# A change to a kernel

A Trainium2 kernel in raw Bass. Each change is traced through the code before it is run; then its result is given, and at the end why.

## The inputs

From the reference program:

~~~python
kernel_name = 'mk_perceiver_d1_seqx_r2_9c17eb'
~~~

The reference program's inputs, by name, type and shape:

~~~text
x: float32 [4, 128, 512]
ctx_1024: float32 [4, 2048, 512]
fside_1x1xSxS2_0: float32 [1, 1, 128, 2048]
L0_xattn_Wq: float32 [512, 512]
L0_xattn_Wk: float32 [512, 512]
L0_xattn_Wv: float32 [512, 512]
L0_xattn_Wo: float32 [512, 512]
L0_attn_lower_bound: float32 [512]
L0_attn_attn_norm_w: float32 [512]
L0_attn_w_i: float32 [512, 512]
L0_attn_w_f: float32 [512, 512]
L0_attn_w_g: float32 [512, 512]
L0_attn_g_norm_w: float32 [512]
L0_attn_w_o: float32 [512, 512]
L0_attn_mlp_norm_w: float32 [512]
L0_attn_w_gate: float32 [2816, 512]
L0_attn_w_down: float32 [512, 1408]
L0_ffn_Wr: float32 [512, 8]
L0_ffn_br: float32 [8]
L0_ffn_W1: float32 [8, 512, 2048]
L0_ffn_b1: float32 [8, 2048]
L0_ffn_W2: float32 [8, 2048, 512]
L0_ffn_b2: float32 [8, 512]
~~~

## The kernel

This version passes the check below. Parts that the changes do not touch are left out, as marked.

~~~python
from contextlib import ExitStack
import concourse.bass as bass
from concourse import mybir
F32 = mybir.dt.float32
F32R = mybir.dt.float32r
BF16 = mybir.dt.bfloat16
I32 = mybir.dt.int32
U32 = mybir.dt.uint32
ALU = mybir.AluOpType
ACT = mybir.ActivationFunctionType
AX = mybir.AxisListType
P = 128
B = 4
D = 512
DT = D // P
KEYS = 2048
# ... lines 17 to 19 left out
QUADS = B * DT
CHUNK = 512
# ... lines 22 to 25 left out
CHUNKS = KEYS // CHUNK
BANK = 512
EXPERTS = 8
# ... lines 29 to 35 left out
MATS = ("i", "f", "g", "o", "gate", "down")
COLS = {"i": DT * D, "f": DT * D, "g": DT * D, "o": DT * D, "gate": DT * 2 * INNER, "down": IT * D}
FIRST = {mat: sum(COLS[m] for m in MATS[:i]) for i, mat in enumerate(MATS)}
TERN_COLS = sum(COLS.values())
BLOCKS = P // DH
RANGES = P // DH
KK = CHUNK // P
STAGES = QUADS // 2
HALF = D // 2
PARTS_OF_VISIT = 4
# ... lines 46 to 51 left out
PIECE = 1024
TERNARY = [(mat, k, 2, 0, D) for mat in MATS[0:4] for k in range(0, DT, 2)]
TERNARY += [("gate", k, 1, lo, min(PIECE, 2 * INNER - lo)) for k in range(DT) for lo in range(0, 2 * INNER, PIECE)]
TERNARY += [("down", k, min(2, IT - k), 0, D) for k in range(0, IT, 2)]
MEAN_AT = (len(TERNARY) + 1) // 2
SCALE_AT = [s for s in range(MEAN_AT + 1, QUADS * BLOCKS)
# ... lines 58 to 63 stand in the diff
    held, used, buffer_of, fresh, freed_by = [None] * BUFFERS, [None] * BUFFERS, [], [], {}
    for i, one in enumerate(chunk):
# ... lines 66 to 71 left out
        at = held.index(one)
# ... lines 73 to 79 left out
        self.sem, self.by, self.turn = sem, by, 0
        self.keys = [key if isinstance(key, tuple) else (key,) for key in keys]
        self.value = {key: (i + 1) * by for i, key in enumerate(self.keys)}
    def at(self, *key):
        return self.sem, self.value[key]
    def made(self, *key):
        assert self.keys[self.turn] == key, (self.keys[self.turn], key)
        self.turn += 1
        return self.sem, self.by
# ... lines 89 to 91 left out
    def made(self):
        self.count += 1
        return self.sem, 1
# ... lines 95 to 98 left out
        self.banks, self.turn, self.of = banks, first, {}
        self.freed = {w: None for w in banks}
    def take(self, use, freed):
        w = self.banks[self.turn % len(self.banks)]
        self.turn += 1
        return w, self.hold(w, use, freed)
    def restart(self):
        self.turn = 0
    def hold(self, w, use, freed):
        before, self.freed[w], self.of[use] = self.freed[w], freed, w
        return before
def perceiver_block(nc, a, out):
    with ExitStack() as life:
        def sb(name, shape, dt, stack=life):
            return stack.enter_context(nc.sbuf_tensor(name, shape, dt))
        def sem(name):
            return life.enter_context(nc.semaphore(name))
        def events(name, keys, by=1):
            return Events(sem(name), list(keys), by)
        psum = life.enter_context(nc.psum_tensor("psum", [P, 8, BANK], F32))
        ident = sb("ident", [P, P], F32)
# ... lines 120 to 122 left out
        x1 = sb("x1", [P, B, D], F32)
        stats = sb("stats", [P, B, 6], F32)
        meanvar = sb("meanvar", [P, B, 2], F32)
        ones = sb("ones", [P, P], F32)
        wmean = sb("wmean", [P, 2, len(MATS)], F32)
# ... lines 128 to 133 stand in the diff
            assert len(names) <= COLUMNS
            return col[:, names[name], :]
        region_w, region_f, region_r = ExitStack(), ExitStack(), ExitStack()
        keys_and_values = sb("keys_and_values", [P, 2, 2, 2 * KEYS], F32, region_w)
        ternary = sb("ternary", [P, TERN_COLS], BF16, region_f)
# ... lines 139 to 157 left out
        bias_ranges = sb("bias_ranges", [P, RANGES, BANK], F32, region_q)
        region_q.close()
# ... lines 160 to 167 stand in the diff
        sums = sb("sums", [P, 2, BLOCKS, QUAD], F32, region_r)
        fold = sb("fold", [P, RANGES, DH], F32, region_r)
# ... lines 170 to 173 left out
        ternary_dram = nc.dram_tensor("ternary_weights", (P, TERN_COLS), BF16, kind="Internal").ap()
        attended = nc.dram_tensor("attended", (D, B * P), F32, kind="Internal").ap()
        rows = lambda w: w.rearrange("(k p) n -> p k n", p=P)
# ... lines 177 to 180 left out
        quads, turns = range(QUADS), range(QUADS * BLOCKS)
        LAST_TURN = turns[-1]
# ... lines 183 to 190 left out
        x_loaded = events("x_loaded", ["first", "again"], 16)
        ctx_in = [events(f"ctx{i}_in", [v for v in FRESH[1:] if BUFFER_OF[v] == i], 16) for i in range(BUFFERS)]
# ... lines 193 to 199 stand in the diff
        first_ctx_high = events("first_ctx_high", range(DT))
# ... lines 201 to 209 left out
        keys_projected, keys_copied = events("keys_projected", key_order), events("keys_copied", key_order)
# ... lines 211 to 221 left out
        multiplied, sums_folded, weighted = (events(name, quads) for name in ("multiplied", "sums_folded", "weighted"))
# ... lines 223 to 226 left out
        wo_done, x1_added = events("wo_done", range(B)), events("x1_added", range(B))
        scores, work = Ring((0, 1, 2, 3)), Ring((4, 5, 6))
# ... lines 229 to 244 left out
        def key_bank(h, c, m):
            use = ("keys", h, c, m)
            return work.of[use] if use in work.of else scores.of[use]
        def highs_after(i, r):
# ... lines 249 to 254 stand in the diff
        def turned_at(s):
# ... lines 256 to 262 left out
        wo_at = {}
        def tensor_attention(pe):
            def project_keys(h, c, m, ks):
                i = VISITS.index(("keys", h, c))
                if ks[0] == 0:
                    w, free = work.take(("keys", h, c, m), keys_copied.at(h, c, m))
# ... lines 269 to 300 left out
            def project_part(i, r):
                kind, h, c = VISITS[i]
                if kind == "keys":
                    project_keys(h, c, r // 2, range(r % 2 * 2, r % 2 * 2 + 2))
                else:
                    project_values(h, c, r)
# ... lines 307 to 329 left out
            def turn_x():
                for t in range(B):
                    w = (t + 1) % QUAD
                    free = scores.hold(w, ("x", t), parts_split.at("x", t))
                    pe.wait_ge(*row_normed.at(0, t))
                    if free:
                        pe.wait_ge(*free)
                    for k in range(DT):
                        mm = pe.transpose(psum[:, w, k * P:(k + 1) * P], x_in[:, t, k * P:(k + 1) * P], ident[:, :])
                    mm.then_inc(*x_turned.made(t))
# ... lines 340 to 381 left out
            def multiply_quad(n):
                h, m = divmod(n, 2)
                pe.wait_ge(*transposed.at(BLOCKS * n + BLOCKS - 1))
                if m == 0:
                    pe.wait_ge(*values_copied.at(h, 0, 1))
                pe.wait_ge(*least_made.at(min(BLOCKS * n + BLOCKS, LAST_TURN)))
                for kb in range(KTILES):
                    for j in range(QUAD):
                        columns = slice(m * P + j * DH, m * P + (j + 1) * DH)
                        mm = pe.matmul(quad_out[j * DH:(j + 1) * DH, :], v(h, kb)[:, columns],
                                       probT[:, j * KTILES + kb, :, :], start=(kb == 0), stop=(kb == KTILES - 1),
                                       tile_position=(0, j * DH))
                mm.then_inc(*multiplied.made(n))
            def fold_sums(n):
                for block in range(BLOCKS):
                    for j in range(QUAD):
                        mm = pe.matmul(sums_out[j * DH:(j + 1) * DH, block * DH:(block + 1) * DH],
                                       sums[:, n % 2, block, j:j + 1].broadcast_to([P, DH]), fold[:, 0, :], start=True,
                                       stop=True, tile_position=(0, j * DH))
                mm.then_inc(*sums_folded.made(n))
            def join_sums():
                pe.wait_ge(*weights_summed.at(len(TERNARY) - 1))
                pe.matmul(mean_out, ones[:, :], wsum[:, :], start=True, stop=True).then_inc(*sums_joined.made("all"))
# ... lines 405 to 431 stand in the diff
                spread_top(s)
                for i, r in parts[turned_at(s):]:
                    project_part(i, r)
                n = quad_weighed_in(s)
# ... lines 436 to 442 stand in the diff
                dve.wait_ge(*ctx_high.at(i))
# ... lines 444 to 484 left out
            def transpose_turn(s):
                n, block = divmod(s, BLOCKS)
                dve.wait_ge(*raised.at(s))
                if block == 0 and n:
                    dve.wait_ge(*multiplied.at(n - 1))
                dve.transpose(probT[:, :, block, :],
                              places_of(s).rearrange("p j (k r) -> p (j k) r", r=DH)).then_inc(*transposed.made(s))
# ... lines 492 to 497 left out
            def join_ranges(s):
                dve.wait_ge(*top_spread.at(s))
                dve.tensor_reduce(shift[:, s % 2, :], top_out.rearrange("p a j -> p j a"), AX.X,
                                  ALU.min).then_inc(*least_made.made(s))
            def invert_sums(n):
                dve.wait_ge(*sums_folded.at(n))
                dve.reciprocal(inverse[:, :], sums_out).then_inc(*own.made())
            def finish(n):
# ... lines 506 to 512 stand in the diff
                dve.wait_ge(*raw_in[u % 2].at(u))
                dve.tensor_reduce(wsum[:, u:u + 1], piece_place(u), AX.X, ALU.add,
                                  apply_absolute_value=True).then_inc(*weights_summed.made(u))
            def find_means():
                dve.wait_ge(*sums_joined.at("all"))
# ... lines 518 to 531 left out
            def scale_weights(p):
# ... lines 533 to 535 left out
                dve.tensor_scalar(place, place, wmean[:, 1, mat:mat + 1], ROUND_MAGIC, ALU.mult,
                                  ALU.add).then_inc(*scaled.made(p))
# ... lines 538 to 540 left out
            def add_attention(b):
# ... lines 542 to 548 stand in the diff
            for a_ in range(RANGES):
# ... lines 550 to 562 left out
            split_query_weights()
# ... lines 564 to 570 stand in the diff
                    finish(n)
# ... lines 572 to 577 stand in the diff
                for u in pieces_summed_in(s):
                    sum_weights(u)
                if s == MEAN_AT:
# ... lines 581 to 587 stand in the diff
                act.wait_ge(*ctx_in[buffer].at(i))
                act.copy(ctx_part[:, buffer, 0, :, :], ctx_raw[:, buffer, 1, :, :]).then_inc(*ctx_high.made(i))
            def copy_keys(h, c, m):
                if h >= 2 and (c, m) == (0, 0):
                    act.wait_ge(*scored.at(BLOCKS * 2 * (h - 1) - 1, QUAD - 1))
                act.wait_ge(*keys_projected.at(h, c, m))
# ... lines 594 to 632 left out
            def make_ternary(p):
# ... lines 634 to 637 left out
                act.activation(ternary_piece[:, 0:k_count * count], piece_place(len(TERNARY) + p), ACT.Identity,
                               bias=magic[:, 1:2], scale=1.0).then_inc(*made_ternary.made(p))
# ... lines 640 to 653 left out
            act.wait_ge(*wv_in.at("all"))
            act.copy(wv_hi[:, :, :], wv_sb[:, :, :]).then_inc(*slice_high.made("wv"))
            scale_queries()
# ... lines 657 to 663 stand in the diff
                for i, r in parts_of(s)[turned_at(s):]:
# ... lines 665 to 670 stand in the diff
            pool.wait_ge(*own.last())
            pool.affine_select(out=ident[:, :], in_=ident[:, :], compare_op=ALU.not_equal, fill=1.0, base=0,
                               pattern=[[-1, P]], channel_multiplier=1).then_inc(*constants.made("ident"))
            pool.wait_ge(*constants.at("ident"))
# ... lines 675 to 701 left out
        def sync_attention(sp):
# ... lines 703 to 714 left out
            def load_piece(u):
                p = u % len(TERNARY)
                mat, k, k_count, lo, count = TERNARY[p]
# ... lines 718 to 721 left out
                sp.dma_start(piece_place(u).rearrange("p (k n) -> p k n", k=k_count),
                             rows(a[f"w_{mat}_t"])[:, k:k + k_count, lo:lo + count]).then_inc(*raw_in[u % 2].made(u))
            def store_piece(p):
                mat, k, k_count, lo, count = TERNARY[p]
                width = 2 * INNER if mat == "gate" else D
                first = FIRST[mat] + k * width + lo
# ... lines 728 to 733 stand in the diff
                    *slice_in[k].made("ctx"))
            sp.dma_start(x_in[:, :, :], a["x"].rearrange("b s d -> s b d")).then_inc(*x_loaded.made("first"))
            load_ctx(1)
            sp.dma_start(wq_sb[:, :, :], rows(a["wq"])).then_inc(*wq_in.made("all"))
            load_ctx(2)
            sp.dma_start(biasmap[:, :], a["bias"]).then_inc(*bias_in.made("all"))
# ... lines 740 to 749 left out
            for s in turns:
# ... lines 751 to 757 left out
                for i, r in parts_of(s):
                    for fresh in FRESH:
                        if r == PARTS_OF_VISIT - 1 and FREED_BY[fresh] == i:
                            load_ctx(fresh)
# ... lines 762 to 773 stand in the diff
        step_row = sb("step_row", [P, B * P], F32, region_2)
        sb("rest_of_keys", [P, 320], F32, region_2)
# ... lines 776 to 789 stand in the diff
# ... lines 790 to 802 left out
        before = sb("before", [P, P], BF16, region_2)
# ... lines 804 to 811 left out
        GROUPS = ((0, BANK), (BANK, BANK), (2 * BANK, INNER - 2 * BANK))
# ... lines 813 to 826 left out
        region_xm = ExitStack()
        xmT = sb("xmT", [P, DT, B * P], F32, region_xm)
# ... lines 829 to 835 stand in the diff
        SQUARED = (("a", 0), ("a", 1), ("a", 2), ("state", 0), ("a", 3), ("o", 0), ("state", 1), ("o", 1),
                   ("residual", 0), ("m", 0), ("state", 2), ("o", 2), ("residual", 1), ("m", 1), ("state", 3), ("o", 3),
# ... lines 838 to 858 left out
        spread_ready, row_turned, row_copied = (events(name, tokens) for name in
                                                ("spread_ready", "row_turned", "row_copied"))
# ... lines 861 to 868 left out
        g_done, g_swished, g_gained = (events(name, tokens) for name in ("g_done", "g_swished", "g_gained"))
        o_done, o_added, residual, x1_joined = (events(name, tokens) for name in
# ... lines 871 to 878 left out
        eight = Ring(tuple(range(8)))
        last = QUADS - 1
# ... lines 881 to 886 left out
        def quantised(key, b):
# ... lines 888 to 895 stand in the diff
                    free = (ring.freed[w] if w in ring.banks else weighted.at(last),)
                for one in free:
                    pe.wait_ge(*one)
                return w
# ... lines 900 to 902 left out
            def turn_whole(key, b):
                w = take((key, b), whole_copied.at(key, b))
                keep_busy(w, FILL.get((key, b), 0))
                pe.wait_ge(*rounded.at(key, b))
                for k in range(DT):
                    mm = pe.transpose(psum[:, w, k * P:(k + 1) * P], rows_f[:, b, k * P:(k + 1) * P], ident[:, :])
                mm.then_inc(*whole_turned.made(key, b))
            def turn_quantum(b):
                pe.wait_ge(*spread_ready.at(b))
                w = take(("row", b), row_copied.at(b))
                pe.transpose(psum[:, w, 0:P], spread[:, b, :], ident[:, :]).then_inc(*row_turned.made(b))
# ... lines 914 to 932 left out
            def turn_state(b):
                w = take(("state", b), gated_rows.at(b))
                keep_busy(w, FILL.get(("state", b), 0))
                pe.wait_ge(*scanned.at(b))
                for c in range(DT):
                    mm = pe.transpose(psum[:, w, c * P:(c + 1) * P], scan[:, 2, b, c * P:(c + 1) * P], ident[:, :])
                mm.then_inc(*state_turned.made(b))
            def multiply_output(b):
                w = take(("o_product", b), o_added.at(b))
                keep_busy(w, FILL.get(("o_product", b), 0))
# ... lines 943 to 947 left out
            def multiply_up(b, i):
                lo, count = GROUPS[i]
# ... lines 950 to 985 left out
            def route(b):
# ... lines 987 to 991 left out
                for k in range(DT):
# ... lines 993 to 1017 stand in the diff
            turn_state(1)
            turn_whole("o", 0)
# ... lines 1020 to 1069 left out
            turn_x2(2)
# ... lines 1071 to 1080 stand in the diff
                dve.tensor_scalar(wmean[:, 0, :], wmean[:, 0, :], 1.0 / 127.0, None,
                                  ALU.mult).then_inc(*centred.made("prepared"))
# ... lines 1083 to 1094 stand in the diff
                dve.tensor_reduce(scalars(key + "_peak")[:, b:b + 1], quantised(key, b), AX.X, ALU.max,
                                  apply_absolute_value=True).then_inc(*peaked.made(key, b))
            def factor(key, b):
                one = slice(b, b + 1)
                quantum, scaling, root = (scalars(key + part)[:, one] for part in ("_quantum", "_factor", "_rn"))
                dve.wait_ge(*quantum_ready.at(key, b))
                dve.reciprocal(scaling, quantum).then_inc(*own.made())
                dve.wait_ge(*own.last())
                dve.tensor_scalar(scaling, scaling, root, 127.0, ALU.mult, ALU.mult).then_inc(*factored.made(key, b))
            def scale(mat, b):
# ... lines 1105 to 1108 left out
                dve.scalar_tensor_tensor(
# ... lines 1110 to 1112 left out
                    ALU.mult).then_inc(*fi_scaled.made(mat, b))
            def recur(b):
                dve.wait_ge(*bounded.at(b))
                dve.wait_ge(*fi_shaped.at("i", b))
                dve.scalar_tensor_tensor(scan[:, 0, b, :], scan[:, 1, b, :], 1.0, scan[:, 0, b, :], ALU.subtract,
                                         ALU.mult, reverse0=True).then_inc(*own.made())
                dve.wait_ge(*own.last())
                for c in range(DT):
                    span = slice(c * P, (c + 1) * P)
                    scanning = dve.tensor_tensor_scan(scan[:, 2, b, span], scan[:, 1, b, span], scan[:, 0, b, span],
                                                      0.0, ALU.mult, ALU.add)
                scanning.then_inc(*scanned.made(b))
            def gate_state(b):
                dve.wait_ge(*squared.at("state", b))
                dve.wait_ge(*g_gained.at(b))
                dve.tensor_tensor(rows_f[:, b, :], psum[:, eight.of["state", b], :], gate_rows[:, b, :],
                                  ALU.mult).then_inc(*gated_rows.made(b))
# ... lines 1130 to 1137 stand in the diff
                dve.wait_ge(*up_swished.at(b, i))
                dve.scalar_tensor_tensor(part, psum[:, eight.of["up", b, i], 0:count], tok[:, 2, b:b + 1], part,
                                         ALU.mult, ALU.mult).then_inc(*up_gated_v.made(b, i))
# ... lines 1141 to 1161 left out
            def best_of(b):
                dve.wait_ge(*logits_done.at(b))
                dve.tensor_tensor(logits[:, b, :], psum[:, eight.of["logits", b], 0:EXPERTS], br[:, :],
                                  ALU.add).then_inc(*logits_ready.made(b))
                dve.wait_ge(*logits_ready.at(b))
# ... lines 1167 to 1194 stand in the diff
            measure_x1(3)
# ... lines 1196 to 1261 left out
            measure_x2(3)
# ... lines 1263 to 1269 stand in the diff
                    act.wait_ge(squared.sem, squared.turn)
                act.activation(junk[:, 0:src.shape[-1]], src, ACT.Square,
                               accum_out=scalars(column)[:, b:b + 1]).then_inc(*squared.made(key, b))
            def square_centred(b):
                square("a", b, centred.at(b), rows_f[:, b, :], "a_rn")
            def square_state(b):
                square("state", b, state_turned.at(b), psum[:, eight.of["state", b], :], "state")
# ... lines 1277 to 1283 stand in the diff
                act.wait_ge(*up_gated_g.at(b))
                square("z", b, up_gated_v.at(b, len(GROUPS) - 1), z[:, b, :], "z_rn")
            def round_rows(key, b):
                act.wait_ge(*factored.at(key, b))
                act.activation(quantised(key, b), quantised(key, b), ACT.Identity, bias=magic[:, 0:1],
                               scale=scalars(key + "_factor")[:, b:b + 1]).then_inc(*rounded.made(key, b))
# ... lines 1290 to 1300 stand in the diff
                act.wait_ge(*fi_scaled.at("f", b))
                act.activation(scan[:, 1, b, :], scan[:, 1, b, :], ACT.Tanh, scale=0.5).then_inc(
                    *fi_shaped.made("f", b))
            def swish_input(b):
                act.wait_ge(*fi_scaled.at("i", b))
                act.activation(scan[:, 0, b, :], scan[:, 0, b, :], ACT.Silu).then_inc(*fi_shaped.made("i", b))
# ... lines 1307 to 1310 left out
            def swish_up(b, i):
                lo, count = GROUPS[i]
# ... lines 1313 to 1315 left out
            def copy_up(b):
# ... lines 1317 to 1321 left out
                act.activation(up[:, :], psum[:, eight.of["up", b, SHARED], :], ACT.Copy,
                               scale=tok[:, 2, b:b + 1]).then_inc(*up_copied.made(b))
            def copy_z(b, k):
                act.wait_ge(*z_turned.at(b, k))
                act.activation(z_place(b, k), z_bank(b, k), ACT.Identity, bias=magic[:, 1:2],
# ... lines 1327 to 1362 stand in the diff
            keep_residual(3)
# ... lines 1364 to 1437 left out
        def gpsimd_recurrence(pool):
# ... lines 1439 to 1476 left out
                pool.tensor_scalar(scalars("minus_mean")[:, b:b + 1], meanvar[:, b, 0:1], rstd, -1.0, ALU.mult,
                                   ALU.mult).then_inc(*row_rooted.made(1, b))
# ... lines 1479 to 1492 left out
            def bound(b):
                pool.wait_ge(*fi_shaped.at("f", b))
                for c in range(DT):
                    span = scan[:, 1, b, c * P:(c + 1) * P]
# ... lines 1497 to 1499 left out
            def gain_gate(b):
                pool.wait_ge(*g_swished.at(b))
                pool.tensor_tensor(gate_rows[:, b, :], gate_rows[:, b, :], gains[:, 1, :],
# ... lines 1503 to 1513 stand in the diff
                pool.wait_ge(*up_swished.at(b, SHARED))
                pool.wait_ge(*up_copied.at(b))
                pool.tensor_tensor(part, part, up[:, :], ALU.mult).then_inc(*up_gated_g.made(b))
# ... lines 1517 to 1522 left out
            def router_constants():
# ... lines 1524 to 1536 left out
                pool.affine_select(out=before[:, :], in_=onesb[:, :], compare_op=ALU.is_gt, fill=0.0, base=0,
# ... lines 1538 to 1543 stand in the diff
            quantum("a", 0)
# ... lines 1545 to 1596 left out
# ... lines 1597 to 1609 stand in the diff
# ... lines 1610 to 1617 left out
# ... lines 1618 to 1644 stand in the diff
# ... lines 1645 to 1663 left out
        gate = sb("gate", [P, B, EXPERTS], F32)
# ... lines 1665 to 1684 left out
        JOBS = [(r, 0, width) for r, width in enumerate(WIDTHS)]
# ... lines 1686 to 2289 left out
        def _(engine):
            tail = vector_attention(engine)
            vector_recurrence(engine, *tail)
# ... lines 2293 to 2300 stand in the diff
            gpsimd_attention(engine)
# ... lines 2302 to 2333 left out
~~~

## The check

Each version is built for the chip and then run in the instruction-level simulator with its race detector on. The run must end, and the outputs must be finite and agree with the reference within bounds. A version can fail by a data race, a semaphore race, a deadlock, NaN or inf, wrong values, a read of memory that it has not written, or a refusal by the build. The simulator fills memory that was never written with NaN and refuses most reads of bytes that still belong to an earlier tile.

## Change 1, to the kernel above

~~~diff
--- before.py
+++ after.py
@@ -58,6 +58,7 @@
             if s < 4 * BLOCKS or s // BLOCKS % DT < DT - 1 and s % BLOCKS != 1][:len(TERNARY)]
 TOP_AT = (3, 3, 3, 3)
 BUFFERS = 3
+EARLY_TURN, EARLY_BATCHES = 59, 3
 HIGH_AT = 2
 def place_visits():
     chunk = [(h // 2, c) for kind, h, c in VISITS]
@@ -128,6 +129,8 @@
         COLUMNS = 23
         col = sb("col", [P, COLUMNS + 2, B], F32)
         minus_half, magic = (col[:, COLUMNS + i, :] for i in range(2))
+        tok = sb("tok", [P, 4, B], F32)
+        lower = sb("lower", [P, 2, DT], F32)
         names = {}
         def scalars(name):
             names.setdefault(name, len(names))
@@ -160,8 +163,12 @@
         prob = sb("prob", [P, 2, QUAD, BANK], F32, region_r)
         probT = sb("probT", [P, QUAD * KTILES, BLOCKS, DH], F32, region_r)
         q_all = sb("q_all", [P, DT, B * P], F32, region_r)
-        raw_piece = sb("raw_piece", [P, 2, PIECE], F32, region_r)
-        ternary_piece = sb("ternary_piece", [P, PIECE], BF16, region_r)
+        region_p = ExitStack()
+        raw_piece = sb("raw_piece", [P, 2, PIECE], F32, region_p)
+        ternary_piece = sb("ternary_piece", [P, PIECE], BF16, region_p)
+        region_p.close()
+        wo_sb = sb("wo_sb", [P, DT, D], F32, region_r)
+        spread = sb("spread", [P, B, P], F32, region_r)
         top = sb("top", [P, 2, QUAD], F32, region_r)
         masked = sb("masked", [P, 2, RANGES, QUAD], F32, region_r)
         shift = sb("shift", [P, 2, QUAD], F32, region_r)
@@ -193,7 +200,7 @@
         raw_in = [events(f"raw_weights{i}_in", range(i, 2 * len(TERNARY), 2), 16) for i in range(2)]
         ternary_stored = events("ternary_stored", range(len(TERNARY)), 16)
         attended_stored = events("attended_stored", quads[:-1], 16)
-        attended_in = events("attended_in", ["wo", "before", "all"], 16)
+        attended_in = events("attended_in", ["wo", *range(B)], 16)
         ternary_in = events("ternary_in", ["recurrence"], 16)
         parts_split = events("parts_split", [*(("x", t) for t in range(B)), "wq"])
         slice_high = events("slice_high", [*(("wk", k) for k in range(DT)), "wq", "wv"])
@@ -249,6 +256,10 @@
             return [fresh for fresh in FRESH if FREED_BY[fresh] == i - 1 and r == HIGH_AT]
         def quad_weighed_in(s):
             return s // BLOCKS - 1 if s % BLOCKS == 0 and s >= BLOCKS else None
+        def attended_of(b):
+            return rows_f[:, b, :].rearrange("p (g t) -> p g t", g=DT)
+        def bank_of(*use):
+            return (work if use in work.of else eight).of[use]
         def piece_place(u):
             mat, k, k_count, lo, count = TERNARY[u % len(TERNARY)]
             return raw_piece[:, u % 2, 0:k_count * count]
@@ -405,27 +416,19 @@
             def add_attention(b, w):
                 wo_at[b] = w
                 if b == 0:
-                    pe.wait_ge(*attended_in.at("before"))
+                    pe.wait_ge(*attended_in.at(B - 2))
                 if b == B - 1:
-                    pe.wait_ge(*attended_in.at("all"))
+                    pe.wait_ge(*attended_in.at(B - 1))
                     pe.wait_ge(*weighted.at(QUADS - 1))
                 for g in range(DT):
-                    mm = pe.matmul(psum[:, w, :], attended_sb[:, g, b * P:(b + 1) * P], wo_sb[:, g, :],
+                    mm = pe.matmul(psum[:, w, :], attended_of(b)[:, g, :], wo_sb[:, g, :],
                                    start=(g == 0), stop=(g == DT - 1))
                 mm.then_inc(*wo_done.made(b))
             def add_attention_early(b):
-                pe.wait_ge(*scores.hold(b, ("wo", b), x1_added.at(b)))
-                add_attention(b, b)
-            project_first_keys()
-            turn_x()
-            for r in range(PARTS_OF_VISIT):
-                project_part(1, r)
-            project_queries()
-            for i in (2, 3):
-                for r in range(PARTS_OF_VISIT):
-                    project_part(i, r)
-            for s in turns:
-                score(s)
+                w, free = work.take(("wo", b), x1_added.at(b))
+                pe.wait_ge(*free)
+                add_attention(b, w)
+            def rest_of_turn(s):
                 parts = parts_of(s)
                 for i, r in parts[:turned_at(s)]:
                     project_part(i, r)
@@ -436,7 +439,18 @@
                 if n is not None:
                     multiply_quad(n)
                     fold_sums(n)
-            return multiply_quad, fold_sums, add_attention, add_attention_early
+            project_first_keys()
+            turn_x()
+            for r in range(PARTS_OF_VISIT):
+                project_part(1, r)
+            project_queries()
+            for i in (2, 3):
+                for r in range(PARTS_OF_VISIT):
+                    project_part(i, r)
+            for s in turns[:EARLY_TURN]:
+                score(s)
+                rest_of_turn(s)
+            return score, rest_of_turn, multiply_quad, fold_sums, add_attention, add_attention_early
         def vector_attention(dve):
             own = vector_own
             def low_of_ctx(i):
@@ -506,7 +520,7 @@
                 dve.wait_ge(*own.last())
                 if n >= 1:
                     dve.wait_ge(*attended_stored.at(n - 1))
-                last = attended_sb[:, DT - 1, (B - 1) * P:B * P]
+                last = attended_of(B - 1)[:, DT - 1, :]
                 dve.tensor_tensor(oT[:, :] if n < QUADS - 1 else last, quad_out, inverse[:, :],
                                   ALU.mult).then_inc(*weighted.made(n))
             def sum_weights(u):
@@ -542,7 +556,7 @@
                 if b == 0:
                     dve.wait_ge(*x_loaded.at("again"))
                 dve.wait_ge(*wo_done.at(b))
-                dve.tensor_tensor(x1[:, b, :], psum[:, wo_at[b], :], resid[:, b, :],
+                dve.tensor_tensor(x_kept[:, b, :], psum[:, wo_at[b], :], x_kept[:, b, :],
                                   ALU.add).then_inc(*x1_added.made(b))
             dve.wait_ge(*constants.at("ident"))
             dve.tensor_reduce(own_range, ident[:, :].rearrange("p (a q) -> p a q", a=RANGES), AX.X, ALU.add)
@@ -564,7 +578,7 @@
             low_of_ctx(2)
             low_of_ctx(3)
             split_value_weights()
-            for s in turns:
+            def begin_turn(s):
                 n = quad_weighed_in(s - 1)
                 if n is not None:
                     invert_sums(n)
@@ -572,6 +586,8 @@
                 for j in range(QUAD):
                     add_bias(s, j)
                 mask_top(s)
+            for s in turns[:EARLY_TURN]:
+                begin_turn(s)
                 if s:
                     transpose_turn(s - 1)
                 join_ranges(s)
@@ -581,7 +597,7 @@
                     find_means()
                 if piece_scaled_in(s) is not None:
                     scale_weights(piece_scaled_in(s))
-            return transpose_turn, invert_sums, finish, add_attention
+            return begin_turn, join_ranges, transpose_turn, invert_sums, finish, add_attention
         def scalar_attention(act):
             def high_of_ctx(i):
                 buffer = BUFFER_OF[i]
@@ -657,7 +673,7 @@
             for i in (2, 3):
                 for r in range(PARTS_OF_VISIT):
                     copy_unit(i, r)
-            for s in turns:
+            def turn(s):
                 for i, r in parts_of(s)[:turned_at(s)]:
                     copy_unit(i, r)
                 raise_turn(s)
@@ -665,6 +681,9 @@
                     copy_unit(i, r)
                 if piece_scaled_in(s - 1) is not None:
                     make_ternary(piece_scaled_in(s - 1))
+            for s in turns[:EARLY_TURN]:
+                turn(s)
+            return turn
         def gpsimd_attention(pool):
             own = gpsimd_own
             pool.memset(ident[:, :], 0.0).then_inc(*own.made())
@@ -728,6 +747,21 @@
                 sp.wait_ge(*made_ternary.at(p))
                 sp.dma_start(ternary_dram[:, first:first + k_count * count],
                              ternary_piece[:, 0:k_count * count]).then_inc(*ternary_stored.made(p))
+            def load_early():
+                sp.dma_start(wo_sb[:, :, :], rows(a["wo"])).then_inc(*attended_in.made("wo"))
+                sp.wait_ge(*attended_stored.at(QUADS - DT - 1))
+                for b in range(EARLY_BATCHES):
+                    sp.dma_start(attended_of(b), attended[:, b * P:(b + 1) * P].rearrange("(g p) t -> p g t", p=P)
+                                 ).then_inc(*attended_in.made(b))
+                sp.dma_start(x_kept[:, :, :], a["x"].rearrange("b s d -> s b d")).then_inc(*x_loaded.made("again"))
+                for n, key in enumerate(("attn_norm", "g_norm", "mlp_norm")):
+                    sp.dma_start(gains[:, n, :], a[key].rearrange("(o d) -> o d", o=1).broadcast_to([P, D])).then_inc(
+                        *small_in.made(key))
+                sp.dma_start(lower[:, 0, :], a["lower"]).then_inc(*lower_in.made("all"))
+                sp.wait_ge(*ternary_stored.at(len(TERNARY) - 1))
+                sp.wait_ge(*keys_projected.at(STAGES - 1, CHUNKS - 1, 1))
+                sp.dma_start(ternary[:, 0:FIRST["gate"]], ternary_dram[:, 0:FIRST["gate"]]).then_inc(
+                    *ternary_in.made("recurrence"))
             for k in range(DT):
                 sp.dma_start(wk_sb[:, k, :], a["wk"][k * P:(k + 1) * P, :]).then_inc(*slice_in[k].made("wk"))
                 sp.dma_start(ctx_raw[:, 0, 1, k, :], a["ctx_t"][0, k * P:(k + 1) * P, 0:CHUNK]).then_inc(
@@ -762,12 +796,14 @@
                 n = quad_weighed_in(s - 1)
                 if n is not None and n < QUADS - 2:
                     store_quad(n)
+                if n == QUADS - 3:
+                    load_early()
             return store_quad
         region_w.close()
         region_2 = ExitStack()
         GATE_AT, STACKED = (16, 8, 0), 24
         rows_f = sb("work", [P, B, D], F32, region_2)
-        resid = sb("resid", [P, B, D], F32, region_2)
+        x_kept = sb("x_kept", [P, B, D], F32, region_2)
         q_intT = sb("q_intT", [P, DT, B * P], BF16, region_2)
         junk = sb("junk", [P, INNER], BF16, region_2)
         gains = sb("gains", [P, 3, D], F32, region_2)
@@ -776,14 +812,9 @@
         scan = sb("scan", [P, 3, B, D], F32, region_2)
         gate_rows = sb("gate_rows", [P, B, D], F32, region_2)
         sb("place_of_ternary", [P, TERN_COLS], BF16, region_2)
-        spread = sb("spread", [P, B, P], F32, region_2)
+        sb("place_of_spread", [P, B, P], F32, region_2)
         up = sb("up", [P, BANK], F32, region_2)
-        tok = sb("tok", [P, 4, B], F32, region_2)
-        lower = sb("lower", [P, 2, DT], F32, region_2)
-        wo_sb = sb("wo_sb", [P, DT, D], F32, region_2)
-        attended_sb = sb("attended_sb", [P, DT, B * P], F32, region_2)
-        sb("rest_of_scores", [P, 24 * 1024 - TERN_COLS // 2 - B * P - BANK - 4 * B - 2 * DT - DT * D - DT * B * P], F32,
-           region_2)
+        sb("rest_of_scores", [P, 24 * 1024 - TERN_COLS // 2 - B * P - BANK], F32, region_2)
         z = sb("z", [P, B, INNER], F32, region_2)
         sb("rest_of_last_scores", [P, B, INNER], BF16, region_2)
         z_intT = sb("z_intT", [P, IT, B * P], BF16, region_2)
@@ -829,7 +860,8 @@
         region_xm.close()
         xm_dram = nc.dram_tensor("xm_rows", (B * P, ROW), F32, kind="Internal").ap()
         tokens = range(B)
-        small_in = events("small_in", ["attn_norm", "g_norm", "mlp_norm", "lower"], 16)
+        small_in = events("small_in", ["attn_norm", "g_norm", "mlp_norm"], 16)
+        lower_in = events("lower_in", ["all"], 16)
         route_in = events("router_in", ["wr", "br", "b1", *(("b2", at) for at in GATE_AT)], 16)
         PEAKED = (("a", 0), ("a", 1), ("a", 2), ("o", 0), ("a", 3), ("o", 1), ("m", 0), ("o", 2), ("m", 1), ("o", 3),
                   ("z", 0), ("m", 2), ("z", 1), ("m", 3), ("z", 2), ("z", 3))
@@ -888,8 +920,12 @@
             return z[:, b, :] if key == "z" else rows_f[:, b, :]
         def tokens_of(b):
             return slice(b * P, (b + 1) * P)
-        def tensor_recurrence(pe, multiply_quad, fold_sums, add_attention, add_attention_early):
+        def tensor_recurrence(pe, score, rest_of_turn, multiply_quad, fold_sums, add_attention, add_attention_early):
             def take(use, *freed):
+                if use[0] in ("row", "a") and use[1] < EARLY_BATCHES:
+                    w, free = work.take(use, freed[0])
+                    pe.wait_ge(*free)
+                    return w
                 w, free = eight.take(use, freed)
                 if free is None:
                     ring = scores if w in scores.banks else work
@@ -993,25 +1029,35 @@
                     mm = pe.matmul(psum[:, w, 0:EXPERTS], xmT[:, k, tokens_of(b)], wr[:, k, :], start=(k == 0),
                                    stop=(k == DT - 1))
                 mm.then_inc(*logits_done.made(b))
+            score(EARLY_TURN)
             add_attention_early(0)
+            rest_of_turn(EARLY_TURN)
+            score(EARLY_TURN + 1)
             add_attention_early(1)
+            rest_of_turn(EARLY_TURN + 1)
+            score(EARLY_TURN + 2)
+            add_attention_early(2)
             turn_quantum(0)
-            add_attention_early(2)
-            multiply_quad(last)
-            fold_sums(last)
+            rest_of_turn(EARLY_TURN + 2)
+            score(EARLY_TURN + 3)
+            turn_whole("a", 0)
             turn_quantum(1)
-            turn_whole("a", 0)
+            rest_of_turn(EARLY_TURN + 3)
+            score(LAST_TURN)
             turn_whole("a", 1)
+            rest_of_turn(LAST_TURN)
             project("f", 0)
             project("i", 0)
             project_gate(0)
             project("f", 1)
+            multiply_quad(last)
+            fold_sums(last)
+            turn_quantum(2)
+            turn_whole("a", 2)
             project("i", 1)
             project_gate(1)
             add_attention(B - 1, take(("wo", B - 1), x1_added.at(B - 1)))
-            turn_quantum(2)
             turn_state(0)
-            turn_whole("a", 2)
             project_gate(2)
             project("f", 2)
             project("i", 2)
@@ -1071,10 +1117,11 @@
             route(2)
             turn_x2(3)
             route(3)
-        def vector_recurrence(dve, transpose_turn, invert_sums, finish, add_attention):
+        def vector_recurrence(dve, begin_turn, join_ranges, transpose_turn, invert_sums, finish, add_attention):
             own = vector_own
             def prepare():
-                dve.wait_ge(*small_in.at("lower"))
+                dve.wait_ge(*lower_in.at("all"))
+                dve.wait_ge(*small_in.at("mlp_norm"))
                 dve.tensor_scalar(lower[:, 1, :], lower[:, 0, :], -0.5, 0.5, ALU.mult, ALU.add).then_inc(*own.made())
                 dve.wait_ge(*own.last())
                 dve.tensor_scalar(lower[:, 0, :], lower[:, 0, :], 0.5, 0.5, ALU.mult, ALU.add)
@@ -1083,12 +1130,12 @@
                 dve.wait_ge(*centred.at("prepared"))
             def measure_x1(b):
                 dve.wait_ge(*x1_added.at(b))
-                dve.bn_stats(stats[:, b, :], x1[:, b, :]).then_inc(*own.made())
+                dve.bn_stats(stats[:, b, :], x_kept[:, b, :]).then_inc(*own.made())
                 dve.wait_ge(*own.last())
                 dve.bn_aggr(meanvar[:, b, :], stats[:, b, :]).then_inc(*row_measured.made(1, b))
             def centre(b):
                 dve.wait_ge(*row_measured.at(1, b))
-                dve.scalar_tensor_tensor(rows_f[:, b, :], x1[:, b, :], meanvar[:, b, 0:1], gains[:, 0, :],
+                dve.scalar_tensor_tensor(rows_f[:, b, :], x_kept[:, b, :], meanvar[:, b, 0:1], gains[:, 0, :],
                                          ALU.subtract, ALU.mult).then_inc(*centred.made(b))
             def peak(key, b, ready):
                 dve.wait_ge(*ready)
@@ -1130,8 +1177,8 @@
             def add_output(b):
                 dve.wait_ge(*residual.at(b))
                 dve.wait_ge(*o_done.at(b))
-                dve.scalar_tensor_tensor(resid[:, b, :], psum[:, eight.of["o_product", b], :], tok[:, 1, b:b + 1],
-                                         resid[:, b, :], ALU.mult, ALU.add).then_inc(*o_added.made(b))
+                dve.scalar_tensor_tensor(x1[:, b, :], psum[:, eight.of["o_product", b], :], tok[:, 1, b:b + 1],
+                                         x1[:, b, :], ALU.mult, ALU.add).then_inc(*o_added.made(b))
             def gate_up(b, i):
                 lo, count = GROUPS[i]
                 part = z[:, b, lo:lo + count]
@@ -1167,28 +1214,43 @@
                 dve.max(best[:, b, :], logits[:, b, :]).then_inc(*own.made())
                 dve.wait_ge(*own.last())
                 dve.max_index(best_at[:, b, :], best[:, b, :], logits[:, b, :]).then_inc(*own.made())
+            begin_turn(EARLY_TURN)
             add_attention(0)
+            transpose_turn(EARLY_TURN - 1)
             measure_x1(0)
+            join_ranges(EARLY_TURN)
             prepare()
             centre(0)
             peak("a", 0, centred.at(0))
-            transpose_turn(LAST_TURN)
-            factor("a", 0)
+            begin_turn(EARLY_TURN + 1)
             add_attention(1)
+            transpose_turn(EARLY_TURN)
             measure_x1(1)
+            join_ranges(EARLY_TURN + 1)
             centre(1)
             peak("a", 1, centred.at(1))
-            invert_sums(last)
-            finish(last)
+            factor("a", 0)
+            begin_turn(EARLY_TURN + 2)
+            transpose_turn(EARLY_TURN + 1)
+            join_ranges(EARLY_TURN + 2)
             add_attention(2)
             measure_x1(2)
             factor("a", 1)
             centre(2)
             peak("a", 2, centred.at(2))
+            begin_turn(EARLY_TURN + 3)
+            transpose_turn(EARLY_TURN + 2)
+            join_ranges(EARLY_TURN + 3)
             factor("a", 2)
+            begin_turn(LAST_TURN)
+            transpose_turn(EARLY_TURN + 3)
+            join_ranges(LAST_TURN)
             scale("f", 0)
+            transpose_turn(LAST_TURN)
             scale("i", 0)
             scale("f", 1)
+            invert_sums(last)
+            finish(last)
             recur(0)
             scale("i", 1)
             add_attention(3)
@@ -1263,7 +1325,7 @@
             normalise_x2(3)
             best_of(2)
             best_of(3)
-        def scalar_recurrence(act):
+        def scalar_recurrence(act, turn):
             def square(key, b, ready, src, column):
                 act.wait_ge(*ready)
                 if squared.turn:
@@ -1277,7 +1339,7 @@
             def square_gated(b):
                 square("o", b, gated_rows.at(b), rows_f[:, b, :], "o_rn")
             def square_residual(b):
-                square("residual", b, o_added.at(b), resid[:, b, :], "residual")
+                square("residual", b, o_added.at(b), x1[:, b, :], "residual")
             def square_gained(b):
                 square("m", b, mlp_gained.at(b), rows_f[:, b, :], "m_rn")
             def square_z(b):
@@ -1290,11 +1352,11 @@
             def copy_whole(key, b):
                 act.wait_ge(*whole_turned.at(key, b))
                 act.activation(q_intT[:, :, tokens_of(b)],
-                               psum[:, eight.of[key, b], :].rearrange("p (k t) -> p k t", t=P), ACT.Identity,
+                               psum[:, bank_of(key, b), :].rearrange("p (k t) -> p k t", t=P), ACT.Identity,
                                bias=magic[:, 1:2], scale=1.0).then_inc(*whole_copied.made(key, b))
             def copy_quantum(b):
                 act.wait_ge(*row_turned.at(b))
-                act.copy(step_row[:, tokens_of(b)], psum[:, eight.of["row", b], 0:P]).then_inc(*row_copied.made(b))
+                act.copy(step_row[:, tokens_of(b)], psum[:, bank_of("row", b), 0:P]).then_inc(*row_copied.made(b))
             def load_silu():
                 act.activation(up[:, 0:1], magic[:, 1:2], ACT.Silu).then_inc(*scalar_own.made())
             def shape_forget(b):
@@ -1327,36 +1389,41 @@
                                scale=1.0).then_inc(*z_copied_a.made(b, k))
             def keep_residual(b):
                 act.wait_ge(*row_rooted.at(1, b))
-                act.activation(resid[:, b, :], x1[:, b, :], ACT.Identity, bias=scalars("minus_mean")[:, b:b + 1],
+                act.activation(x1[:, b, :], x_kept[:, b, :], ACT.Identity, bias=scalars("minus_mean")[:, b:b + 1],
                                scale=scalars("rstd1")[:, b:b + 1]).then_inc(*residual.made(b))
             def copy_x2(b):
                 act.wait_ge(*x2_turned.at(b))
                 act.copy(xmT[:, :, tokens_of(b)],
                          psum[:, eight.of["x", b], :].rearrange("p (k t) -> p k t", k=DT)).then_inc(
                              *x2_copied.made(b))
-            load_silu()
+            turn(EARLY_TURN)
             square_centred(0)
-            keep_residual(0)
+            turn(EARLY_TURN + 1)
+            square_centred(1)
             round_rows("a", 0)
             copy_quantum(0)
-            square_centred(1)
-            keep_residual(1)
+            turn(EARLY_TURN + 2)
+            square_centred(2)
             round_rows("a", 1)
-            square_centred(2)
             copy_whole("a", 0)
             copy_quantum(1)
+            turn(EARLY_TURN + 3)
+            round_rows("a", 2)
             copy_whole("a", 1)
-            keep_residual(2)
-            round_rows("a", 2)
+            turn(LAST_TURN)
+            load_silu()
             shape_forget(0)
             swish_input(0)
             swish_gate(0)
+            keep_residual(0)
+            copy_quantum(2)
+            copy_whole("a", 2)
             shape_forget(1)
+            swish_input(1)
             swish_gate(1)
-            swish_input(1)
-            copy_quantum(2)
+            keep_residual(1)
+            keep_residual(2)
             square_state(0)
-            copy_whole("a", 2)
             square_centred(3)
             swish_gate(2)
             square_gated(0)
@@ -1503,11 +1570,11 @@
                                    ALU.mult).then_inc(*g_gained.made(b))
             def gain_residual(b):
                 pool.wait_ge(*o_added.at(b))
-                pool.tensor_tensor(rows_f[:, b, :], resid[:, b, :], gains[:, 2, :],
+                pool.tensor_tensor(rows_f[:, b, :], x1[:, b, :], gains[:, 2, :],
                                    ALU.mult).then_inc(*mlp_gained.made(b))
             def join_residual(b):
                 pool.wait_ge(*o_added.at(b))
-                pool.tensor_tensor(x1[:, b, :], x1[:, b, :], resid[:, b, :], ALU.add).then_inc(*x1_joined.made(b))
+                pool.tensor_tensor(x1[:, b, :], x_kept[:, b, :], x1[:, b, :], ALU.add).then_inc(*x1_joined.made(b))
             def gate_up(b):
                 lo, count = GROUPS[SHARED]
                 part = z[:, b, lo:lo + count]
@@ -1538,6 +1605,7 @@
                                    pattern=[[1, P]], channel_multiplier=-1)
                 pool.affine_select(out=not_before[:, :], in_=onesb[:, :], compare_op=ALU.is_gt, fill=0.0, base=1,
                                    pattern=[[-1, P]], channel_multiplier=1).then_inc(*constants.made("router"))
+            pool.wait_ge(*ternary_stored.at(len(TERNARY) - 1))
             least_centred(0)
             normalise_x1(0)
             root_centred(0)
@@ -1597,13 +1665,13 @@
             join_residual(1)
             join_residual(2)
             gate_up(1)
-            join_residual(3)
             gain_residual(3)
             least("residual", 3)
             root_z(1)
             quantum("z", 1)
             root_gained(3)
             quantum("m", 3)
+            join_residual(3)
             split_b2()
             normalise_x2(0)
             gate_up(2)
@@ -1618,27 +1686,16 @@
             normalise_x2(3)
         def sync_recurrence(sp, store_quad):
             lo, hi = FIRST["gate"], FIRST["down"]
-            sp.dma_start(resid[:, :, :], a["x"].rearrange("b s d -> s b d")).then_inc(*x_loaded.made("again"))
-            for n, key in enumerate(("attn_norm", "g_norm", "mlp_norm")):
-                sp.dma_start(gains[:, n, :], a[key].rearrange("(o d) -> o d", o=1).broadcast_to([P, D])).then_inc(
-                    *small_in.made(key))
             sp.wait_ge(*values_projected.at(STAGES - 1, 0, 1))
-            sp.dma_start(wo_sb[:, :, :], rows(a["wo"])).then_inc(*attended_in.made("wo"))
-            sp.wait_ge(*attended_stored.at(QUADS - DT - 1))
-            sp.dma_start(attended_sb[:, :, 0:(B - 1) * P], attended[:, 0:(B - 1) * P].rearrange("(k p) t -> p k t", p=P)
-                         ).then_inc(*attended_in.made("before"))
-            sp.dma_start(lower[:, 0, :], a["lower"]).then_inc(*small_in.made("lower"))
-            sp.wait_ge(*ternary_stored.at(len(TERNARY) - 1))
-            sp.dma_start(ternary[:, 0:lo], ternary_dram[:, 0:lo]).then_inc(*ternary_in.made("recurrence"))
             store_quad(last - 1)
             sp.dma_start(ternary[:, lo:hi], ternary_dram[:, lo:hi]).then_inc(*wq_in.made("gate"))
-            sp.wait_ge(*attended_in.at("before"))
+            sp.wait_ge(*attended_in.at(B - 2))
             sp.wait_ge(*attended_stored.at(last - 1))
-            sp.dma_start(attended_sb[:, 0:DT - 1, (B - 1) * P:B * P],
-                         attended[0:D - P, (B - 1) * P:B * P].rearrange("(k p) t -> p k t", p=P)
-                         ).then_inc(*attended_in.made("all"))
+            sp.dma_start(attended_of(B - 1)[:, 0:DT - 1, :],
+                         attended[0:D - P, (B - 1) * P:B * P].rearrange("(g p) t -> p g t", p=P)
+                         ).then_inc(*attended_in.made(B - 1))
             sp.dma_start(ternary[:, hi:TERN_COLS], ternary_dram[:, hi:TERN_COLS]).then_inc(*wv_in.made("down"))
-            sp.wait_ge(*weighted.at(last))
+            sp.wait_ge(*wo_done.at(B - 1))
             sp.dma_start(wr[:, :, :], a["wr"].rearrange("(k p) e -> p k e", p=P)).then_inc(*route_in.made("wr"))
             sp.dma_start(br[:, :], a["br"].rearrange("(o e) -> o e", o=1).broadcast_to([P, EXPERTS])).then_inc(
                 *route_in.made("br"))
@@ -2293,8 +2350,8 @@
             vector_experts(engine)
         @block.scalar
         def _(engine):
-            scalar_attention(engine)
-            scalar_recurrence(engine)
+            turn = scalar_attention(engine)
+            scalar_recurrence(engine, turn)
             scalar_experts(engine)
         @block.gpsimd
         def _(engine):
~~~

### Trace

1. The hunks, in the diff's order:
   - Constants: `EARLY_TURN, EARLY_BATCHES = 59, 3`.
   - `tok` and `lower` move to permanent space.
   - `raw_piece` and `ternary_piece` go into `region_p`, which is closed at once. `wo_sb` and `spread` then take its bytes.
   - `attended_in` is keyed `wo, 0..3`; `lower_in` splits from `small_in`.
   - `attended_of(b)` is a view of `rows_f`, and `bank_of` picks `work` or `eight`.
   - Early output products move from the scores banks to `work` banks 4 to 6.
   - Turns 59 to 63 move into the recurrence functions of PE, DVE and ACT.
   - `load_early` is added to the sync queue.
   - `resid` becomes `x_kept`; `x1` now holds the residual.
   - `project("f",0)`, `project("i",0)`, `project_gate(0)` and `project("f",1)` move ahead of `multiply_quad(last)`.
   - On DVE `scale` moves ahead of `finish(last)`. ACT gets a new order, and Pool gets one wait and a moved `join_residual(3)`.

2. Sizes of the new overlay. `raw_piece` is 2*1024*4 = 8192 bytes and `ternary_piece` is 2048. `wo_sb` is 4*512*4 = 8192 and `spread` is 4*128*4 = 2048. So `wo_sb` lies on `raw_piece` and `spread` on `ternary_piece`, and the overlay itself does not move the later addresses.

3. Can `wo_sb` be loaded over a live `raw_piece`? `load_early` runs when `quad_weighed_in(s - 1)` is 13, at s = 57. If INNER is 1408, TERNARY has 8 + 12 + 6 = 26 pieces. `SCALE_AT` starts at 14 and yields 2, 9, 9 and 6 turns, ending at 55, and `make_ternary` of the last piece falls in ACT's turn 56. `store_piece` holds `sp.wait_ge(*made_ternary.at(p))`; its call site is left out. If that call precedes the end of turn 57, the wait covers the load. For `spread`, Pool now begins with `pool.wait_ge(*ternary_stored.at(len(TERNARY) - 1))`, so the store DMAs have read `ternary_piece`.

4. What lies under `region_2`? `keys_and_values` is 2*2*4096*4 = 65536 bytes, four slots of 16384.
   - `rows_f` and `x_kept` take 8192 each and fill slot 0.
   - `q_intT` 4096, `junk` 2816, `gains` 6144, `step_row` 2048 and `rest_of_keys` 1280 total 16384, which fills slot 1 exactly and confirms INNER = 1408.
   - `scan` takes 24576: `scan[:, 0]` and `scan[:, 1]` fill slot 2, and `scan[:, 2]` is the first half of slot 3.
   - `gate_rows` takes 8192, the second half of slot 3.

5. Which stage is alive at s = 57? Stage h serves quads 2h and 2h+1. `copy_keys` waits for the last score of stage h-2, so there are two buffers by parity. Stage 6 is finished once quad 13 is weighted, and `store_quad(13)` precedes `load_early`. Its line with the `weighted` wait is left out, but the old code wrote `gains` and `resid` from the same queue without a further printed wait. Thus stage 7's values should not be in slots 0 or 1; they lie in slot 2 or slot 3.

6. PSUM ring. `wo0`, `wo1`, `wo2`, `row0`, `a0`, `row1`, `a1`, `row2` and `a2` use `work`. Without projection units between them, `row0` waits for `x1_added(0)`, `a0` for `x1_added(1)`, `row1` for `x1_added(2)` and `a1` for `row_copied(0)`. Each is produced before it is needed. If each projection takes one bank, the four moved ones take `eight` banks 0 to 3, and bank 7, which waits for `weighted(last)`, comes only after `multiply_quad(last)`. `bank_of` finds batches 0 to 2 in `work.of`.

7. Is there a cycle in the interleaving? At turn 61 PE runs `turn_quantum(0)` before `spread_top(61)`. DVE has already issued `peak("a", 0, ...)` and `factor("a", 0)`, ahead of `join_ranges(61)`. ACT's `copy_quantum(0)` precedes `turn(61)`, and PE's transpose precedes `rest_of_turn(61)`. At 62, `factor("a", 1)` precedes `begin_turn(61 + 1)`, and `rounded("a", 0)` is available. At 63, `scale("f", 0)` follows `join_ranges(63)` and needs PE's `project("f", 0)`, which follows `rest_of_turn(63)`. The visible chain advances.

8. `attended_of(0..2)` is read by PE, then `centre(b)` overwrites `rows_f[:, b]` after `row_measured`, `x1_added` and `wo_done`. For batch 3, `finish(15)` writes only g = 3 while the DMA writes g = 0 to 2. The ordering closes.

9. Now the early projections against `multiply_quad(15)`. It has h = 7, m = 1 and reads `v(h, kb)[:, columns]` for 16 values of kb, with columns 128 to 255. The new PE order is `project("f",0)`, `project("i",0)`, `project_gate(0)`, `project("f",1)`, then `multiply_quad(last)`. So g_done(0) can be raised before the last quad reads stage 7's values. Who consumes it? ACT runs `turn(LAST_TURN)`, `load_silu()`, `shape_forget(0)`, `swish_input(0)`, `swish_gate(0)`. The last produces `g_swished`, after which Pool's `gain_gate` multiplies `gate_rows[:, b, :]` in place; therefore `swish_gate(0)` fills `gate_rows[:, 0, :]`.

10. Are those bytes stage 7's values? With keys before values in either index order, stage 7's values are slot 3, bytes 49152 to 65535. `gate_rows[:, 0, :]` is bytes 57344 to 59391. With 256 contiguous columns per kb, that is kb = 8 and 9, and m = 1 columns are among them.
    - Does a wait hold ACT back? `swish_input(0)` waits for `fi_scaled("i", 0)`, which DVE makes after `transpose_turn(63)` and before `invert_sums(last)`. That proves `transposed(63)`, not `multiplied(15)`.
    - Before the change PE issued `multiply_quad(last)` ahead of `project_gate(0)`. PE matmuls complete in program order, as the Trainium skill's TensorE page states, so g_done carried that protection. The reorder removes it.
    - If values lay in slot 2 instead, `scale("f", 0)` and `scale("i", 0)` would meet them, again before `multiplied(15)`.

11. Would `recur(0)` suffer too? It comes after `finish(last)`, which follows `sums_folded(15)`, issued after the last product. That write to `scan[:, 2]` is ordered; only the ACT write to `gate_rows` escapes.

12. The body of `swish_gate` and the definition of `v` are left out. An extra wait on `multiplied` there would close the point, but no printed line shows one. Even if values survived by timing, the race detector would report the unordered pair. Everything before it in the traced order closes or rests on omitted lines. The forecast is a data race between ACT's `gate_rows[:, 0]` write (or DVE's `scan` write) and PE's read of stage 7 values in `multiply_quad(15)`.

Verdict before the run: it fails with a data race (chance of passing: 27 in 100).

### Result

The version failed with a data race.

~~~text
RaceCondition: Single-core race (core 0)
READ(keys_and_values) without proper synchronization with prior op WRITE(gate_rows) which is Activation instruction #466, but this READ is only synchronized with Activation instructions through #462.
Prior Instruction I-15140 : ACT Activation wait:S[g_done]>=1 out=[dt.float32@gate_rows_set:[[2048, 128], [1, 512]]] in=[dt.float32@psum_set+1024:[[4096, 128], [1, 512]], 0, dt.float32@tok_set:[[16, 128], [1, 1]], 0] func=ActivationFunctionType.Silu  update:S[g_swished]++1
Current Instruction I-5211 :  PE Matmult out=[dt.float32@psum_set+3584:[[4096, 32], [1, 128]]] in=[dt.float32@probT_set+1024:[[8192, 128], [1, 128]], dt.float32@keys_and_values_set+14464:[[16384, 128], [1, 32]]] start_tensor_calc=False stop_tensor_calc=False tile_size=(128, 32) tile_position=(0, 0) 
~~~

## Trying a fix

Steps 9 and 10: `gate_rows[:, 0, :]` starts at element 14336, and PE I-5211 reads 14464, which is kb 8, m = 1. ACT I-15140 waits only for `g_done`. A `multiplied` wait before `swish_gate(0)` supplies the missing order and keeps the early projections.

~~~diff
--- before.py
+++ after.py
@@ -1415,4 +1415,5 @@
             shape_forget(0)
             swish_input(0)
+            act.wait_ge(*multiplied.at(QUADS - 1))
             swish_gate(0)
             keep_residual(0)
~~~

The ACT write now follows the last product, and Pool's `gain_gate(0)` follows ACT. `project_gate(1)` is already behind that product on PE, and `recur(0)` behind `finish(last)`. No cycle shows: before `multiply_quad(last)` PE needs `turn(LAST_TURN)` and earlier copies, all ahead of the new wait. The risk is a second race that this one hid, for instance in the early ternary load, whose underlying bytes are left out. Chance of passing: 73 in 100.

The patched version passed the check.

The pass confirms that no race or deadlock remains in the checked run; the patched version was not run on a chip. The wait cures the fault: it orders the gate write, and through `g_swished` Pool's rewrite, after the last product. It gives up the overlap of `swish_gate(0)`, and of all ACT work queued behind it, with `multiply_quad(last)`. Moving `project_gate(0)` behind that product, not tried, would be another place.

## Why change 1 failed

The rule is that a write over shared bytes needs an ordering after the other engine's last read; it comes from the check's message and the code. Before the change `multiply_quad(last)` stood ahead of `project_gate(0)`. The Trainium skill's TensorE page says that matmuls complete in program order, so `g_done` covered the read.

A chip could be harmed too: the skill's architecture page says that engines run independently and that unsynced access to one memory is a hazard (not run).

The trace in hindsight. Steps 9 and 10 decided it, and the message bears them out.

Step 11's "only the ACT write to `gate_rows` escapes" is not established: by the printed lines `gain_gate(0)` on Pool also rewrites `gate_rows[:, 0, :]`, waiting only for `g_swished`. Whether an earlier wait in Pool's queue orders it cannot be seen, because its place there is left out. In the patched version it follows the new wait through `g_swished`.

The result settles the doubts on `v` and `swish_gate`: the values are in slot 3, and no left-out wait orders the gate write after the last product. It also rules out step 12's alternative of a DVE `scan` write for this pair. The pass clears the checked run, while the lines on which steps 3 and 5 rest, the call site of `store_piece` and the wait inside `store_quad`, stay left out.

To carry over. When work of a next phase is moved ahead of the last reader of an overlaid buffer, list every buffer that its consumers fill. Where such a buffer shares bytes that the reader still needs, the moved work's completion semaphore no longer covers the read, so check that another wait orders the write after it.
